# A change to a kernel

A Trainium2 kernel in raw Bass. Each change is traced through the code before it is run; then its result is given, and at the end why.

## The inputs

The reference program's inputs, by name, type and shape:

~~~text
x: float32 [64, 256, 256]
ctx_1024: float32 [64, 77, 256]
mask_BxSxS2_ik0: int32 [64, 256, 77]
g_xattn: float32 [1]
g_ffn: float32 [1]
L0_xattn_W: float32 [256, 256]
L0_xattn_b: float32 [256]
L0_ffn_weight: float32 [256, 256]
~~~

## The kernel

This version passes the check below.

~~~python
from contextlib import ExitStack
import concourse.bass as bass
from concourse import mybir
F32 = mybir.dt.float32
F32R = mybir.dt.float32r
I32 = mybir.dt.int32
ALU = mybir.AluOpType
ACT = mybir.ActivationFunctionType
AX = mybir.AxisListType
P = 128
R = 4
EPS = 1e-5
NEG = -1e9
DMA = 16
def flamingo_block(nc: bass.Bass, x: bass.AP, ctx: bass.AP, mask: bass.AP, g_xattn: bass.AP,
                   g_ffn: bass.AP, w_q: bass.AP, b_q: bass.AP, w_ffn: bass.AP, out: bass.AP):
    NB, S, D = x.shape
    K = ctx.shape[1]
    T = S // P
    C = D // P
    assert T == 2 and C == 2 and K <= P and NB % R == 0 and R * K <= 512 and T * D <= 512
    x_rows = x.rearrange("b (p j) d -> b p j d", j=T)
    out_rows = out.rearrange("b (p j) d -> b p j d", j=T)
    mask_rows = mask.rearrange("b (p j) k -> b p j k", j=T)
    ctx_keys = ctx.rearrange("b k d -> k b d")
    with ExitStack() as stack:
        def sb(name, shape, dt=F32):
            return stack.enter_context(nc.sbuf_tensor(name, shape, dt))
        def ps(name, shape):
            return stack.enter_context(nc.psum_tensor(name, shape, F32))
        def sem(name):
            return stack.enter_context(nc.semaphore(name))
        ident = sb("ident", [P, P])
        wq_raw = sb("wq_raw", [P, C, D])
        wq_c = sb("wq_c", [P, C, D])
        wf_raw = sb("wf_raw", [P, C, D])
        wf_pos = sb("wf_pos", [P, C, D])
        wf_sign = sb("wf_sign", [P, C, D])
        wf_c = sb("wf_c", [P, C, D])
        wf_t = sb("wf_t", [P, C, D], F32R)
        row_sum = sb("row_sum", [P, 2 * C])
        row_mean = sb("row_mean", [P, 2 * C])
        bq_col = sb("bq_col", [P, C])
        g_raw = sb("g_raw", [P, 2])
        g_tanh = sb("g_tanh", [P, 2])
        gate_attn = sb("gate_attn", [P, T])
        gate_ffn = sb("gate_ffn", [P, T])
        minus_half = sb("minus_half", [P, T])
        eps = sb("eps", [P, T])
        x_in = sb("x_in", [P, R, T, D])
        mask_in = sb("mask_in", [P, R, T, K], I32)
        ctx_v = sb("ctx_v", [K, R, D])
        ctx_q = sb("ctx_q", [K, R, D])
        ctx_t = sb("ctx_t", [P, C, R, K])
        m_sb = sb("m_sb", [P, C, R, K])
        nb_ctx = sb("nb_ctx", [K, R])
        xs = sb("xs", [P, 2, T, D])
        x_t = sb("x_t", [P, 2, C, S])
        l_t = sb("l_t", [K, 2, S])
        neg_mask = sb("neg_mask", [P, 2, T, K])
        neg_l = sb("neg_l", [P, 2, T, K])
        neg_max = sb("neg_max", [P, R, T])
        prob = sb("prob", [P, 2, T, K])
        prob_sum = sb("prob_sum", [P, R, T])
        recip = sb("recip", [P, R, T])
        c1 = sb("c1", [P, R, T])
        p_t = sb("p_t", [K, 2, S])
        x1 = sb("x1", [P, R, T, D])
        x1_hi = sb("x1_hi", [P, 2, C, S], F32R)
        x1_lo = sb("x1_lo", [P, 2, C, S], F32R)
        st1 = sb("st1", [P, 2, T, 6])
        mv1 = sb("mv1", [P, R, T, 2])
        ve1 = sb("ve1", [P, R, T])
        rstd1 = sb("rstd1", [P, R, T])
        st2 = sb("st2", [P, 2, T, 6])
        mv2 = sb("mv2", [P, R, T, 2])
        ve2 = sb("ve2", [P, R, T])
        rstd2 = sb("rstd2", [P, R, T])
        c2 = sb("c2", [P, R, T])
        y = sb("y", [P, R, T, D])
        xt_ps = ps("xt_ps", [P, C, S])
        ctx_ps = ps("ctx_ps", [P, 512])
        lt_ps = ps("lt_ps", [P, 512])
        row_ps = ps("row_ps", [P, 512])
        pt_ps = ps("pt_ps", [P, 512])
        pv_ps = ps("pv_ps", [P, T, D])
        x1t_ps = ps("x1t_ps", [P, C, S])
        ffn_ps = ps("ffn_ps", [P, T, D])
        const_loaded = sem("const_loaded")
        ident_ready = sem("ident_ready")
        half_ready = sem("half_ready")
        gate_ready = sem("gate_ready")
        tanh_ready = sem("tanh_ready")
        prep_step = sem("prep_step")
        wq_ready = sem("wq_ready")
        wf_ready = sem("wf_ready")
        wft_psum = sem("wft_psum")
        wft_ready = sem("wft_ready")
        x_loaded = [sem(f"x_loaded{r}") for r in range(R)]
        mask_loaded = [sem(f"mask_loaded{r}") for r in range(R)]
        ctxv_loaded = [sem(f"ctxv_loaded{r}") for r in range(R)]
        ctxq_loaded = sem("ctxq_loaded")
        y_stored = [sem(f"y_stored{r}") for r in range(R)]
        stats1_part = sem("stats1_part")
        stats1_done = sem("stats1_done")
        ve1_done = sem("ve1_done")
        rstd1_done = sem("rstd1_done")
        xs_done = sem("xs_done")
        negmask_done = sem("negmask_done")
        xt_psum = sem("xt_psum")
        xt_done = sem("xt_done")
        lt_psum = sem("lt_psum")
        lt_done = sem("lt_done")
        row_psum = sem("row_psum")
        logits_done = sem("logits_done")
        exp_done = sem("exp_done")
        pt_psum = sem("pt_psum")
        pt_done = sem("pt_done")
        recip_done = sem("recip_done")
        c1_done = sem("c1_done")
        pv_psum = sem("pv_psum")
        x1_done = sem("x1_done")
        stats2_part = sem("stats2_part")
        stats2_done = sem("stats2_done")
        ve2_done = sem("ve2_done")
        rstd2_done = sem("rstd2_done")
        c2_done = sem("c2_done")
        x1t_psum = sem("x1t_psum")
        hi_done = sem("hi_done")
        lo_done = sem("lo_done")
        ffn_psum = sem("ffn_psum")
        y_done = sem("y_done")
        ctx_psum = sem("ctx_psum")
        ctx_done = sem("ctx_done")
        def at_least(eng, s, value):
            if not isinstance(value, int) or value > 0:
                eng.wait_ge(s, value)
        def landed(t0, n):
            return t0 * (DMA // R) + DMA * (n // R + 1)
        def exists(t0, n):
            return not isinstance(t0, int) or 0 <= t0 + n < NB
        FIRST = R
        LAST = NB - R
        END = NB + 3
        def pipeline(eng, slot):
            for t in range(FIRST):
                slot(t - t % R, t % R)
            with eng.Fori(FIRST // R, LAST // R) as group:
                for r in range(R):
                    slot(group * R, r)
            for t in range(LAST, END):
                slot(t - t % R, t % R)
        block = stack.enter_context(nc.Block())
        @block.sync
        def _(sp):
            def load(t0, n):
                i = n % R
                sp.dma_start(x_in[:, i], x_rows[t0 + n]).then_inc(x_loaded[i], DMA)
                sp.dma_start(mask_in[:, i], mask_rows[t0 + n]).then_inc(mask_loaded[i], DMA)
                sp.dma_start(ctx_v[:, i], ctx_keys[:, t0 + n]).then_inc(ctxv_loaded[i], DMA)
            sp.dma_start(ctx_q[:], ctx_keys[:, 0:R]).then_inc(ctxq_loaded, DMA)
            sp.dma_start(wq_raw[:], w_q.rearrange("(c p) i -> p c i", c=C)).then_inc(const_loaded, DMA)
            sp.dma_start(x_in[:, 0], x_rows[0]).then_inc(x_loaded[0], DMA)
            sp.dma_start(bq_col[:], b_q.rearrange("(c p) -> p c", c=C),
                         allow_slow_non_contiguous=True).then_inc(const_loaded, DMA)
            sp.dma_start(g_raw[:, 0:1], g_xattn.partition_broadcast(P)).then_inc(const_loaded, DMA)
            sp.dma_start(g_raw[:, 1:2], g_ffn.partition_broadcast(P)).then_inc(const_loaded, DMA)
            sp.dma_start(wf_raw[:], w_ffn.rearrange("(c p) i -> p c i", c=C)).then_inc(const_loaded, DMA)
            sp.dma_start(mask_in[:, 0], mask_rows[0]).then_inc(mask_loaded[0], DMA)
            sp.dma_start(ctx_v[:, 0], ctx_keys[:, 0]).then_inc(ctxv_loaded[0], DMA)
            for n in range(1, R - 1):
                load(0, n)
            def slot(t0, r):
                t = t0 + r
                if r == 0 and exists(t0, R):
                    sp.wait_ge(ctx_psum, t + 2)
                    sp.dma_start(ctx_q[:], ctx_keys[:, bass.ds(t0 + R, R)]).then_inc(ctxq_loaded, DMA)
                if exists(t0, r - 3):
                    i = (r - 3) % R
                    at_least(sp, y_done, t - 2)
                    sp.dma_start(out_rows[t - 3], y[:, i]).then_inc(y_stored[i], DMA)
                if exists(t0, r + 3):
                    at_least(sp, x1_done, t)
                    at_least(sp, pv_psum, t)
                    at_least(sp, negmask_done, t)
                    load(t0, r + 3)
            pipeline(sp, slot)
            for i in range(R):
                sp.wait_ge(y_stored[i], DMA * (NB // R))
        @block.gpsimd
        def _(pool):
            pool.memset(ident[:], 0.0).then_inc(ident_ready, 1)
            pool.memset(minus_half[:], -0.5).then_inc(half_ready, 1)
            pool.memset(eps[:], EPS).then_inc(half_ready, 1)
            pool.wait_ge(ident_ready, 1)
            pool.affine_select(out=ident[:], in_=ident[:], compare_op=ALU.not_equal, fill=1.0, base=0,
                               pattern=[[-1, P]], channel_multiplier=1).then_inc(ident_ready, 1)
            pool.wait_ge(half_ready, 2)
            def add_eps(mv, ve, i, k, stats, ve_done):
                pool.wait_ge(stats, k)
                pool.tensor_tensor(ve[:, i], mv[:, i, :, 1], eps[:], ALU.add).then_inc(ve_done, 1)
            def power(ve, res, i, k, ve_done, res_done):
                pool.wait_ge(ve_done, k)
                pool.tensor_tensor(res[:, i], ve[:, i], minus_half[:], ALU.pow).then_inc(res_done, 1)
            def negmask(n):
                pool.tensor_scalar(neg_mask[:, n % 2], mask_in[:, n % R], -1.0, NEG, ALU.add,
                                   ALU.mult).then_inc(negmask_done, 1)
            add_eps(mv1, ve1, 0, 1, stats1_done, ve1_done)
            power(ve1, rstd1, 0, 1, ve1_done, rstd1_done)
            add_eps(mv1, ve1, 1, 2, stats1_done, ve1_done)
            power(ve1, rstd1, 1, 2, ve1_done, rstd1_done)
            pool.wait_ge(mask_loaded[0], DMA)
            negmask(0)
            pool.wait_ge(gate_ready, 2)
            def slot(t0, r):
                t = t0 + r
                if exists(t0, r + 1):
                    at_least(pool, logits_done, t)
                    pool.wait_ge(mask_loaded[(r + 1) % R], landed(t0, r + 1))
                if exists(t0, r + 1) and exists(t0, r - 1):
                    add_eps(mv1, ve1, (r + 1) % R, t + 2, stats1_done, ve1_done)
                if exists(t0, r + 1):
                    negmask(r + 1)
                if exists(t0, r + 1) and exists(t0, r - 1):
                    power(ve1, rstd1, (r + 1) % R, t + 2, ve1_done, rstd1_done)
                if exists(t0, r - 2):
                    i = (r - 2) % R
                    add_eps(mv2, ve2, i, t - 1, stats2_done, ve2_done)
                    power(ve2, rstd2, i, t - 1, ve2_done, rstd2_done)
                    pool.wait_ge(rstd2_done, t - 1)
                    pool.tensor_tensor(c2[:, i], rstd2[:, i], gate_ffn[:], ALU.mult).then_inc(c2_done, 1)
            pipeline(pool, slot)
        @block.scalar
        def _(act):
            def scale_rows(t0, n):
                i = n % R
                act.wait_ge(rstd1_done, t0 + n + 1)
                act.wait_ge(x_loaded[i], landed(t0, n))
                at_least(act, xt_psum, t0 + n - 1)
                for j in range(T):
                    ins = act.activation(xs[:, n % 2, j], x_in[:, i, j], ACT.Copy,
                                         scale=rstd1[:, i, j:j + 1])
                ins.then_inc(xs_done, 1)
            def keys_step(half, count):
                act.wait_ge(ctx_psum, count)
                act.activation(ctx_t[:, :, 2 * half:2 * half + 2, :],
                               ctx_ps[:, 0:C * 2 * K].rearrange("p (c b k) -> p c b k", c=C, b=2),
                               ACT.Copy).then_inc(ctx_done, 1)
            def m_step(c, count):
                act.wait_ge(ctx_psum, count)
                if c == 0:
                    act.activation(nb_ctx[:], ctx_ps[0:K, R * K:R * K + R], ACT.Copy, scale=-1.0)
                act.activation(m_sb[:, c], ctx_ps[:, 0:R * K].rearrange("p (b k) -> p b k", b=R),
                               ACT.Copy).then_inc(ctx_done, 1)
            act.wait_ge(const_loaded, 5 * DMA)
            act.activation(g_tanh[:], g_raw[:], ACT.Tanh).then_inc(tanh_ready, 1)
            keys_step(0, 1)
            keys_step(1, 2)
            m_step(0, 3)
            scale_rows(0, 0)
            act.wait_ge(wft_psum, 1)
            act.activation(wf_t[:], ffn_ps[:], ACT.Copy).then_inc(wft_ready, 1)
            def slot(t0, r):
                t = t0 + r
                if exists(t0, r):
                    act.wait_ge(xt_psum, t + 1)
                    at_least(act, lt_psum, t - 1)
                    act.activation(x_t[:, r % 2], xt_ps[:], ACT.Copy).then_inc(xt_done, 1)
                if r == 0 and exists(t0, r):
                    m_step(1, t + 4)
                if r in (1, 2) and exists(t0, R):
                    keys_step(r - 1, t + 4)
                if exists(t0, r - 1):
                    act.wait_ge(pt_psum, t)
                    at_least(act, pv_psum, t - 2)
                    act.activation(p_t[:, (r - 1) % 2], pt_ps[0:K, 0:S], ACT.Copy).then_inc(pt_done, 1)
                if exists(t0, r - 2):
                    act.wait_ge(x1t_psum, t - 1)
                    at_least(act, ffn_psum, t - 3)
                    act.activation(x1_hi[:, r % 2], x1t_ps[:], ACT.Copy).then_inc(hi_done, 1)
                if exists(t0, r):
                    act.wait_ge(lt_psum, t + 1)
                    at_least(act, row_psum, t - 1)
                    act.activation(l_t[:, r % 2], lt_ps[0:K, 0:S], ACT.Identity, scale=-1.0,
                                   bias=nb_ctx[:, r:r + 1]).then_inc(lt_done, 1)
                if exists(t0, r + 1):
                    scale_rows(t0, r + 1)
                if r == 3 and exists(t0, R):
                    m_step(0, t + 4)
                if exists(t0, r):
                    act.wait_ge(logits_done, t + 1)
                    at_least(act, pt_psum, t - 1)
                    for j in range(T):
                        ins = act.activation(prob[:, r % 2, j], neg_l[:, r % 2, j], ACT.Exp, scale=-1.0,
                                             bias=neg_max[:, r, j:j + 1],
                                             accum_out=prob_sum[:, r, j:j + 1])
                    ins.then_inc(exp_done, 1)
            pipeline(act, slot)
        @block.vector
        def _(dve):
            def moments(src, st, i, n, part):
                for j in range(T):
                    ins = dve.bn_stats(st[:, n % 2, j], src[:, i, j])
                ins.then_inc(part, 1)
            def combine(st, mv, i, n, done):
                for j in range(T):
                    ins = dve.bn_aggr(mv[:, i, j], st[:, n % 2, j])
                ins.then_inc(done, 1)
            def stats1(n):
                dve.wait_ge(x_loaded[n], DMA)
                moments(x_in, st1, n, n, stats1_part)
                dve.wait_ge(stats1_part, n + 1)
                combine(st1, mv1, n, n, stats1_done)
            step = [0]
            def prepared(ins):
                step[0] += 1
                ins.then_inc(prep_step, 1)
                return step[0]
            dve.wait_ge(const_loaded, 5 * DMA)
            dve.wait_ge(prep_step, prepared(dve.tensor_reduce(row_sum[:, 0:C], wq_raw[:], AX.X, ALU.add)))
            dve.wait_ge(prep_step, prepared(dve.tensor_scalar(row_mean[:, 0:C], row_sum[:, 0:C], 1.0 / D,
                                                              None, ALU.mult)))
            for c in range(C):
                ins = dve.tensor_scalar(wq_c[:, c], wq_raw[:, c], row_mean[:, c:c + 1], None, ALU.subtract)
            ins.then_inc(wq_ready, 1)
            stats1(0)
            stats1(1)
            dve.wait_ge(prep_step, prepared(dve.tensor_scalar(wf_pos[:], wf_raw[:], 0.0, None, ALU.is_gt)))
            dve.wait_ge(prep_step, prepared(dve.tensor_scalar(wf_sign[:], wf_raw[:], 0.0, None, ALU.is_lt)))
            dve.wait_ge(prep_step, prepared(dve.tensor_tensor(wf_sign[:], wf_pos[:], wf_sign[:],
                                                              ALU.subtract)))
            dve.wait_ge(prep_step, prepared(dve.tensor_reduce(row_sum[:, C:2 * C], wf_sign[:], AX.X, ALU.add)))
            dve.wait_ge(prep_step, prepared(dve.tensor_scalar(row_mean[:, C:2 * C], row_sum[:, C:2 * C],
                                                              1.0 / D, None, ALU.mult)))
            for c in range(C):
                ins = dve.tensor_scalar(wf_c[:, c], wf_sign[:, c], row_mean[:, C + c:C + c + 1], None,
                                        ALU.subtract)
            ins.then_inc(wf_ready, 1)
            dve.wait_ge(tanh_ready, 1)
            for j in range(T):
                dve.tensor_copy(gate_attn[:, j:j + 1], g_tanh[:, 0:1])
                ins = dve.tensor_copy(gate_ffn[:, j:j + 1], g_tanh[:, 1:2])
                ins.then_inc(gate_ready, 1)
            def slot(t0, r):
                t = t0 + r
                if exists(t0, r + 1) and exists(t0, r - 1):
                    dve.wait_ge(stats1_part, t + 2)
                if exists(t0, r - 3):
                    i = (r - 3) % R
                    dve.wait_ge(ffn_psum, t - 2)
                    dve.wait_ge(c2_done, t - 2)
                    if exists(t0, r - 7):
                        dve.wait_ge(y_stored[i], landed(t0, r - 7))
                    for j in range(T):
                        ins = dve.scalar_tensor_tensor(out=y[:, i, j], in0=ffn_ps[:, j],
                                                       scalar=c2[:, i, j:j + 1], in1=x1[:, i, j],
                                                       op0=ALU.mult, op1=ALU.add)
                    ins.then_inc(y_done, 1)
                if exists(t0, r + 1) and exists(t0, r - 1):
                    combine(st1, mv1, (r + 1) % R, r + 1, stats1_done)
                if exists(t0, r - 2):
                    dve.wait_ge(x1_done, t - 1)
                    moments(x1, st2, (r - 2) % R, r, stats2_part)
                if exists(t0, r - 1):
                    i = (r - 1) % R
                    dve.wait_ge(exp_done, t)
                    dve.reciprocal(recip[:, i], prob_sum[:, i]).then_inc(recip_done, 1)
                if exists(t0, r - 2):
                    dve.wait_ge(stats2_part, t - 1)
                    dve.wait_ge(hi_done, t - 1)
                    dve.tensor_tensor(x1_lo[:, r % 2], x1t_ps[:], x1_hi[:, r % 2].bitcast(F32),
                                      ALU.subtract).then_inc(lo_done, 1)
                    combine(st2, mv2, (r - 2) % R, r, stats2_done)
                if exists(t0, r):
                    dve.wait_ge(row_psum, t + 1)
                    dve.wait_ge(negmask_done, t + 1)
                    at_least(dve, exp_done, t - 1)
                if exists(t0, r - 1):
                    i = (r - 1) % R
                    dve.wait_ge(recip_done, t)
                    dve.tensor_tensor(c1[:, i], recip[:, i], gate_attn[:], ALU.mult).then_inc(c1_done, 1)
                if exists(t0, r):
                    for j in range(T):
                        ins = dve.tensor_tensor_reduce(out=neg_l[:, r % 2, j],
                                                       in0=row_ps[:, j * K:(j + 1) * K],
                                                       in1=neg_mask[:, r % 2, j], scale=1.0, scalar=3.0e38,
                                                       op0=ALU.add, op1=ALU.min,
                                                       accum_out=neg_max[:, r, j:j + 1])
                    ins.then_inc(logits_done, 1)
                if exists(t0, r - 1):
                    i = (r - 1) % R
                    dve.wait_ge(pv_psum, t)
                    dve.wait_ge(c1_done, t)
                    for j in range(T):
                        ins = dve.scalar_tensor_tensor(out=x1[:, i, j], in0=pv_ps[:, j],
                                                       scalar=c1[:, i, j:j + 1], in1=x_in[:, i, j],
                                                       op0=ALU.mult, op1=ALU.add)
                    ins.then_inc(x1_done, 1)
                if exists(t0, r + 2):
                    dve.wait_ge(x_loaded[(r + 2) % R], landed(t0, r + 2))
                    moments(x_in, st1, (r + 2) % R, r, stats1_part)
            pipeline(dve, slot)
        @block.tensor
        def _(pe):
            def keys_step(half, count):
                at_least(pe, ctx_done, count - 1)
                for c in range(C):
                    for b in range(2):
                        at = (c * 2 + b) * K
                        ins = pe.transpose(ctx_ps[:, at:at + K],
                                           ctx_q[:, 2 * half + b, c * P:(c + 1) * P], ident[0:K, 0:K])
                ins.then_inc(ctx_psum, 1)
            def m_step(c, count):
                pe.wait_ge(ctx_done, count - 1)
                if c == 0:
                    for b in range(R):
                        for o in range(C):
                            pe.matmul(ctx_ps[0:K, R * K + b:R * K + b + 1], ctx_t[:, o, b],
                                      bq_col[:, o:o + 1], start=(o == 0), stop=(o == C - 1))
                for o in range(C):
                    ins = pe.matmul(ctx_ps[:, 0:R * K], wq_c[:, o, c * P:(c + 1) * P],
                                    ctx_t[:, o].rearrange("p b k -> p (b k)"),
                                    start=(o == 0), stop=(o == C - 1))
                ins.then_inc(ctx_psum, 1)
            pe.wait_ge(ident_ready, 2)
            pe.wait_ge(ctxq_loaded, DMA)
            keys_step(0, 1)
            keys_step(1, 2)
            pe.wait_ge(const_loaded, 5 * DMA)
            pe.wait_ge(wq_ready, 1)
            m_step(0, 3)
            pe.wait_ge(wf_ready, 1)
            for i in range(C):
                for o in range(C):
                    ins = pe.transpose(ffn_ps[:, i, o * P:(o + 1) * P], wf_c[:, o, i * P:(i + 1) * P],
                                       ident[:])
            ins.then_inc(wft_psum, 1)
            pe.wait_ge(wft_ready, 1)
            def slot(t0, r):
                t = t0 + r
                if exists(t0, r):
                    pe.wait_ge(xs_done, t + 1)
                    at_least(pe, xt_done, t)
                    for c in range(C):
                        for j in range(T):
                            ins = pe.transpose(xt_ps[:, c, j * P:(j + 1) * P],
                                               xs[:, r % 2, j, c * P:(c + 1) * P], ident[:])
                    ins.then_inc(xt_psum, 1)
                if r == 0 and exists(t0, r):
                    m_step(1, t + 4)
                if r in (1, 2) and exists(t0, R):
                    pe.wait_ge(ctxq_loaded, landed(t0, R))
                    keys_step(r - 1, t + 4)
                if exists(t0, r - 1):
                    pe.wait_ge(exp_done, t)
                    at_least(pe, pt_done, t - 1)
                    for j in range(T):
                        ins = pe.transpose(pt_ps[0:K, j * P:(j + 1) * P], prob[:, (r - 1) % 2, j], ident[:])
                    ins.then_inc(pt_psum, 1)
                if exists(t0, r - 2):
                    pe.wait_ge(x1_done, t - 1)
                    at_least(pe, lo_done, t - 2)
                    for c in range(C):
                        for j in range(T):
                            ins = pe.transpose(x1t_ps[:, c, j * P:(j + 1) * P],
                                               x1[:, (r - 2) % R, j, c * P:(c + 1) * P], ident[:])
                    ins.then_inc(x1t_psum, 1)
                if exists(t0, r):
                    pe.wait_ge(xt_done, t + 1)
                    if r == 0:
                        pe.wait_ge(ctx_done, t + 4)
                    at_least(pe, lt_done, t)
                    for c in range(C):
                        ins = pe.matmul(lt_ps[0:K, 0:S], m_sb[:, c, r], x_t[:, r % 2, c],
                                        start=(c == 0), stop=(c == C - 1))
                    ins.then_inc(lt_psum, 1)
                if exists(t0, r - 1):
                    i = (r - 1) % R
                    pe.wait_ge(pt_done, t)
                    pe.wait_ge(ctxv_loaded[i], landed(t0, r - 1))
                    at_least(pe, x1_done, t - 1)
                    for j in range(T):
                        ins = pe.matmul(pv_ps[:, j], p_t[:, (r - 1) % 2, j * P:(j + 1) * P], ctx_v[:, i],
                                        start=True, stop=True)
                    ins.then_inc(pv_psum, 1)
                if exists(t0, r):
                    pe.wait_ge(lt_done, t + 1)
                    at_least(pe, logits_done, t)
                    for j in range(T):
                        ins = pe.transpose(row_ps[:, j * K:(j + 1) * K], l_t[:, r % 2, j * P:(j + 1) * P],
                                           ident[0:K, 0:K])
                    ins.then_inc(row_psum, 1)
                if r == 3 and exists(t0, R):
                    m_step(0, t + 4)
                if exists(t0, r - 2):
                    pe.wait_ge(lo_done, t - 1)
                    at_least(pe, y_done, t - 2)
                    for j in range(T):
                        for n, part in enumerate((x1_hi, x1_lo)):
                            for c in range(C):
                                ins = pe.matmul(ffn_ps[:, j], part[:, r % 2, c, j * P:(j + 1) * P],
                                                wf_t[:, c], start=(n == 0 and c == 0),
                                                stop=(n == 1 and c == C - 1))
                    ins.then_inc(ffn_psum, 1)
            pipeline(pe, slot)
_INS = ["x", "ctx_1024", "mask_BxSxS2_ik0", "g_xattn", "g_ffn", "L0_xattn_W", "L0_xattn_b", "L0_ffn_weight"]
def kernel(**inputs):
    import numpy as _np
    import concourse.bacc as _bacc
    from concourse import mybir as _mybir
    from concourse.bass_utils import run_bass_kernel_spmd as _run
    nc = _bacc.Bacc("TRN2", target_bir_lowering=False, num_devices=1)
    arrays, args = {}, []
    for name in _INS:
        a = _np.ascontiguousarray(inputs[name])
        arrays[f"in_{name}_dram"] = a
        args.append(nc.dram_tensor(f"in_{name}_dram", a.shape, _mybir.dt.from_np(a.dtype), kind="ExternalInput").ap())
    out = nc.dram_tensor("out_0_dram", inputs["x"].shape, _mybir.dt.float32, kind="ExternalOutput").ap()
    flamingo_block(nc, *args, out)
    r = _run(nc, [arrays], core_ids=[0])
    return r.results[0]["out_0_dram"]
~~~

## The check

Each version is built for the chip and then run in the instruction-level simulator with its race detector on. The run must end, and the outputs must be finite and agree with the reference within bounds. A version can fail by a data race, a semaphore race, a deadlock, NaN or inf, wrong values, a read of memory that it has not written, or a refusal by the build. The simulator fills memory that was never written with NaN and refuses most reads of bytes that still belong to an earlier tile.

## Change 1, to the kernel above

~~~diff
--- before.py
+++ after.py
@@ -47,13 +47,13 @@
         gate_ffn = sb("gate_ffn", [P, T])
         minus_half = sb("minus_half", [P, T])
         eps = sb("eps", [P, T])
+        one = sb("one", [P, T])
         x_in = sb("x_in", [P, R, T, D])
         mask_in = sb("mask_in", [P, R, T, K], I32)
         ctx_v = sb("ctx_v", [K, R, D])
         ctx_q = sb("ctx_q", [K, R, D])
-        ctx_t = sb("ctx_t", [P, C, R, K])
+        ctx_t = sb("ctx_t", [P, C, 2, K])
         m_sb = sb("m_sb", [P, C, R, K])
-        nb_ctx = sb("nb_ctx", [K, R])
         xs = sb("xs", [P, 2, T, D])
         x_t = sb("x_t", [P, 2, C, S])
         l_t = sb("l_t", [K, 2, S])
@@ -72,11 +72,14 @@
         mv1 = sb("mv1", [P, R, T, 2])
         ve1 = sb("ve1", [P, R, T])
         rstd1 = sb("rstd1", [P, R, T])
+        mr1 = sb("mr1", [P, R, T])
+        shift1 = sb("shift1", [P, R, T])
         st2 = sb("st2", [P, 2, T, 6])
         mv2 = sb("mv2", [P, R, T, 2])
         ve2 = sb("ve2", [P, R, T])
         rstd2 = sb("rstd2", [P, R, T])
         c2 = sb("c2", [P, R, T])
+        ffn_scaled = sb("ffn_scaled", [P, 2, D])
         y = sb("y", [P, R, T, D])
         xt_ps = ps("xt_ps", [P, C, S])
         ctx_ps = ps("ctx_ps", [P, 512])
@@ -99,12 +102,14 @@
         x_loaded = [sem(f"x_loaded{r}") for r in range(R)]
         mask_loaded = [sem(f"mask_loaded{r}") for r in range(R)]
         ctxv_loaded = [sem(f"ctxv_loaded{r}") for r in range(R)]
-        ctxq_loaded = sem("ctxq_loaded")
+        ctxq_loaded = [sem(f"ctxq_loaded{h}") for h in range(R // 2)]
         y_stored = [sem(f"y_stored{r}") for r in range(R)]
         stats1_part = sem("stats1_part")
         stats1_done = sem("stats1_done")
         ve1_done = sem("ve1_done")
         rstd1_done = sem("rstd1_done")
+        mr1_done = sem("mr1_done")
+        shift1_done = sem("shift1_done")
         xs_done = sem("xs_done")
         negmask_done = sem("negmask_done")
         xt_psum = sem("xt_psum")
@@ -129,7 +134,9 @@
         hi_done = sem("hi_done")
         lo_done = sem("lo_done")
         ffn_psum = sem("ffn_psum")
+        ffn_scaled_done = sem("ffn_scaled_done")
         y_done = sem("y_done")
+        y_last_done = sem("y_last_done")
         ctx_psum = sem("ctx_psum")
         ctx_done = sem("ctx_done")
         def at_least(eng, s, value):
@@ -158,7 +165,7 @@
                 sp.dma_start(x_in[:, i], x_rows[t0 + n]).then_inc(x_loaded[i], DMA)
                 sp.dma_start(mask_in[:, i], mask_rows[t0 + n]).then_inc(mask_loaded[i], DMA)
                 sp.dma_start(ctx_v[:, i], ctx_keys[:, t0 + n]).then_inc(ctxv_loaded[i], DMA)
-            sp.dma_start(ctx_q[:], ctx_keys[:, 0:R]).then_inc(ctxq_loaded, DMA)
+            sp.dma_start(ctx_q[:, 0:2], ctx_keys[:, 0:2]).then_inc(ctxq_loaded[0], DMA)
             sp.dma_start(wq_raw[:], w_q.rearrange("(c p) i -> p c i", c=C)).then_inc(const_loaded, DMA)
             sp.dma_start(x_in[:, 0], x_rows[0]).then_inc(x_loaded[0], DMA)
             sp.dma_start(bq_col[:], b_q.rearrange("(c p) -> p c", c=C),
@@ -168,16 +175,19 @@
             sp.dma_start(wf_raw[:], w_ffn.rearrange("(c p) i -> p c i", c=C)).then_inc(const_loaded, DMA)
             sp.dma_start(mask_in[:, 0], mask_rows[0]).then_inc(mask_loaded[0], DMA)
             sp.dma_start(ctx_v[:, 0], ctx_keys[:, 0]).then_inc(ctxv_loaded[0], DMA)
-            for n in range(1, R - 1):
-                load(0, n)
+            load(0, 1)
+            sp.dma_start(ctx_q[:, 2:4], ctx_keys[:, 2:4]).then_inc(ctxq_loaded[1], DMA)
+            load(0, 2)
             def slot(t0, r):
                 t = t0 + r
-                if r == 0 and exists(t0, R):
-                    sp.wait_ge(ctx_psum, t + 2)
-                    sp.dma_start(ctx_q[:], ctx_keys[:, bass.ds(t0 + R, R)]).then_inc(ctxq_loaded, DMA)
+                if r % 2 == 0 and exists(t0, r + 4):
+                    sp.wait_ge(ctx_psum, 2 * t + 1)
+                    sp.dma_start(ctx_q[:, r:r + 2],
+                                 ctx_keys[:, bass.ds(t + 4, 2)]).then_inc(ctxq_loaded[r // 2], DMA)
                 if exists(t0, r - 3):
                     i = (r - 3) % R
                     at_least(sp, y_done, t - 2)
+                    at_least(sp, y_last_done, t - 2)
                     sp.dma_start(out_rows[t - 3], y[:, i]).then_inc(y_stored[i], DMA)
                 if exists(t0, r + 3):
                     at_least(sp, x1_done, t)
@@ -192,10 +202,11 @@
             pool.memset(ident[:], 0.0).then_inc(ident_ready, 1)
             pool.memset(minus_half[:], -0.5).then_inc(half_ready, 1)
             pool.memset(eps[:], EPS).then_inc(half_ready, 1)
+            pool.memset(one[:], 1.0).then_inc(half_ready, 1)
             pool.wait_ge(ident_ready, 1)
             pool.affine_select(out=ident[:], in_=ident[:], compare_op=ALU.not_equal, fill=1.0, base=0,
                                pattern=[[-1, P]], channel_multiplier=1).then_inc(ident_ready, 1)
-            pool.wait_ge(half_ready, 2)
+            pool.wait_ge(half_ready, 3)
             def add_eps(mv, ve, i, k, stats, ve_done):
                 pool.wait_ge(stats, k)
                 pool.tensor_tensor(ve[:, i], mv[:, i, :, 1], eps[:], ALU.add).then_inc(ve_done, 1)
@@ -205,58 +216,67 @@
             def negmask(n):
                 pool.tensor_scalar(neg_mask[:, n % 2], mask_in[:, n % R], -1.0, NEG, ALU.add,
                                    ALU.mult).then_inc(negmask_done, 1)
-            add_eps(mv1, ve1, 0, 1, stats1_done, ve1_done)
-            power(ve1, rstd1, 0, 1, ve1_done, rstd1_done)
-            add_eps(mv1, ve1, 1, 2, stats1_done, ve1_done)
-            power(ve1, rstd1, 1, 2, ve1_done, rstd1_done)
+            def shift(i, k):
+                pool.wait_ge(rstd1_done, k)
+                pool.tensor_tensor(mr1[:, i], mv1[:, i, :, 0], rstd1[:, i], ALU.mult).then_inc(mr1_done, 1)
+                pool.wait_ge(mr1_done, k)
+                pool.tensor_tensor(shift1[:, i], one[:], mr1[:, i], ALU.subtract).then_inc(shift1_done, 1)
+            for n in range(2):
+                add_eps(mv1, ve1, n, n + 1, stats1_done, ve1_done)
+                power(ve1, rstd1, n, n + 1, ve1_done, rstd1_done)
+                shift(n, n + 1)
             pool.wait_ge(mask_loaded[0], DMA)
             negmask(0)
             pool.wait_ge(gate_ready, 2)
             def slot(t0, r):
                 t = t0 + r
-                if exists(t0, r + 1):
-                    at_least(pool, logits_done, t)
-                    pool.wait_ge(mask_loaded[(r + 1) % R], landed(t0, r + 1))
                 if exists(t0, r + 1) and exists(t0, r - 1):
                     add_eps(mv1, ve1, (r + 1) % R, t + 2, stats1_done, ve1_done)
-                if exists(t0, r + 1):
-                    negmask(r + 1)
-                if exists(t0, r + 1) and exists(t0, r - 1):
                     power(ve1, rstd1, (r + 1) % R, t + 2, ve1_done, rstd1_done)
+                    shift((r + 1) % R, t + 2)
+                if exists(t0, r - 3):
+                    i = (r - 3) % R
+                    pool.wait_ge(ffn_scaled_done, t - 2)
+                    if exists(t0, r - 7):
+                        pool.wait_ge(y_stored[i], landed(t0, r - 7))
+                    pool.tensor_tensor(y[:, i, T - 1], ffn_scaled[:, (r - 3) % 2], x1[:, i, T - 1],
+                                       ALU.add).then_inc(y_last_done, 1)
                 if exists(t0, r - 2):
                     i = (r - 2) % R
                     add_eps(mv2, ve2, i, t - 1, stats2_done, ve2_done)
                     power(ve2, rstd2, i, t - 1, ve2_done, rstd2_done)
                     pool.wait_ge(rstd2_done, t - 1)
                     pool.tensor_tensor(c2[:, i], rstd2[:, i], gate_ffn[:], ALU.mult).then_inc(c2_done, 1)
+                if exists(t0, r + 1):
+                    pool.wait_ge(mask_loaded[(r + 1) % R], landed(t0, r + 1))
+                    at_least(pool, logits_done, t)
+                    negmask(r + 1)
             pipeline(pool, slot)
         @block.scalar
         def _(act):
             def scale_rows(t0, n):
                 i = n % R
-                act.wait_ge(rstd1_done, t0 + n + 1)
+                act.wait_ge(shift1_done, t0 + n + 1)
                 act.wait_ge(x_loaded[i], landed(t0, n))
                 at_least(act, xt_psum, t0 + n - 1)
                 for j in range(T):
-                    ins = act.activation(xs[:, n % 2, j], x_in[:, i, j], ACT.Copy,
-                                         scale=rstd1[:, i, j:j + 1])
+                    ins = act.activation(xs[:, n % 2, j], x_in[:, i, j], ACT.Identity,
+                                         scale=rstd1[:, i, j:j + 1], bias=shift1[:, i, j:j + 1])
                 ins.then_inc(xs_done, 1)
-            def keys_step(half, count):
+            def keys_step(count):
                 act.wait_ge(ctx_psum, count)
-                act.activation(ctx_t[:, :, 2 * half:2 * half + 2, :],
-                               ctx_ps[:, 0:C * 2 * K].rearrange("p (c b k) -> p c b k", c=C, b=2),
+                act.activation(ctx_t[:], ctx_ps[:, 0:C * 2 * K].rearrange("p (c b k) -> p c b k", c=C, b=2),
                                ACT.Copy).then_inc(ctx_done, 1)
-            def m_step(c, count):
+            def m_step(c, pair, count):
                 act.wait_ge(ctx_psum, count)
-                if c == 0:
-                    act.activation(nb_ctx[:], ctx_ps[0:K, R * K:R * K + R], ACT.Copy, scale=-1.0)
-                act.activation(m_sb[:, c], ctx_ps[:, 0:R * K].rearrange("p (b k) -> p b k", b=R),
-                               ACT.Copy).then_inc(ctx_done, 1)
+                act.activation(m_sb[:, c, 2 * pair:2 * pair + 2],
+                               ctx_ps[:, 0:2 * K].rearrange("p (b k) -> p b k", b=2),
+                               ACT.Copy).then_inc(ctx_done, c + 1)
             act.wait_ge(const_loaded, 5 * DMA)
             act.activation(g_tanh[:], g_raw[:], ACT.Tanh).then_inc(tanh_ready, 1)
-            keys_step(0, 1)
-            keys_step(1, 2)
-            m_step(0, 3)
+            keys_step(1)
+            m_step(0, 0, 2)
+            m_step(1, 0, 4)
             scale_rows(0, 0)
             act.wait_ge(wft_psum, 1)
             act.activation(wf_t[:], ffn_ps[:], ACT.Copy).then_inc(wft_ready, 1)
@@ -266,10 +286,10 @@
                     act.wait_ge(xt_psum, t + 1)
                     at_least(act, lt_psum, t - 1)
                     act.activation(x_t[:, r % 2], xt_ps[:], ACT.Copy).then_inc(xt_done, 1)
-                if r == 0 and exists(t0, r):
-                    m_step(1, t + 4)
-                if r in (1, 2) and exists(t0, R):
-                    keys_step(r - 1, t + 4)
+                if r % 2 == 0 and exists(t0, r + 2):
+                    keys_step(2 * t + 5)
+                if r % 2 == 1 and exists(t0, r + 1):
+                    m_step(1, (r // 2 + 1) % 2, 2 * t + 6)
                 if exists(t0, r - 1):
                     act.wait_ge(pt_psum, t)
                     at_least(act, pv_psum, t - 2)
@@ -278,15 +298,21 @@
                     act.wait_ge(x1t_psum, t - 1)
                     at_least(act, ffn_psum, t - 3)
                     act.activation(x1_hi[:, r % 2], x1t_ps[:], ACT.Copy).then_inc(hi_done, 1)
+                if exists(t0, r - 3):
+                    act.wait_ge(c2_done, t - 2)
+                    act.wait_ge(ffn_psum, t - 2)
+                    at_least(act, y_last_done, t - 4)
+                    act.activation(ffn_scaled[:, (r - 3) % 2], ffn_ps[:, T - 1], ACT.Copy,
+                                   scale=c2[:, (r - 3) % R, T - 1:T]).then_inc(ffn_scaled_done, 1)
                 if exists(t0, r):
                     act.wait_ge(lt_psum, t + 1)
                     at_least(act, row_psum, t - 1)
-                    act.activation(l_t[:, r % 2], lt_ps[0:K, 0:S], ACT.Identity, scale=-1.0,
-                                   bias=nb_ctx[:, r:r + 1]).then_inc(lt_done, 1)
+                    act.activation(l_t[:, r % 2], lt_ps[0:K, 0:S], ACT.Copy,
+                                   scale=-1.0).then_inc(lt_done, 1)
                 if exists(t0, r + 1):
                     scale_rows(t0, r + 1)
-                if r == 3 and exists(t0, R):
-                    m_step(0, t + 4)
+                if r % 2 == 0 and exists(t0, r + 2):
+                    m_step(0, (r // 2 + 1) % 2, 2 * t + 6)
                 if exists(t0, r):
                     act.wait_ge(logits_done, t + 1)
                     at_least(act, pt_psum, t - 1)
@@ -318,6 +344,8 @@
                 return step[0]
             dve.wait_ge(const_loaded, 5 * DMA)
             dve.wait_ge(prep_step, prepared(dve.tensor_reduce(row_sum[:, 0:C], wq_raw[:], AX.X, ALU.add)))
+            dve.wait_ge(prep_step, prepared(dve.tensor_tensor(row_sum[:, 0:C], row_sum[:, 0:C], bq_col[:],
+                                                              ALU.subtract)))
             dve.wait_ge(prep_step, prepared(dve.tensor_scalar(row_mean[:, 0:C], row_sum[:, 0:C], 1.0 / D,
                                                               None, ALU.mult)))
             for c in range(C):
@@ -345,26 +373,25 @@
                 t = t0 + r
                 if exists(t0, r + 1) and exists(t0, r - 1):
                     dve.wait_ge(stats1_part, t + 2)
+                if exists(t0, r - 1):
+                    dve.wait_ge(exp_done, t)
+                    dve.reciprocal(recip[:, (r - 1) % R], prob_sum[:, (r - 1) % R]).then_inc(recip_done, 1)
+                if exists(t0, r + 1) and exists(t0, r - 1):
+                    combine(st1, mv1, (r + 1) % R, r + 1, stats1_done)
                 if exists(t0, r - 3):
                     i = (r - 3) % R
                     dve.wait_ge(ffn_psum, t - 2)
                     dve.wait_ge(c2_done, t - 2)
                     if exists(t0, r - 7):
                         dve.wait_ge(y_stored[i], landed(t0, r - 7))
-                    for j in range(T):
+                    for j in range(T - 1):
                         ins = dve.scalar_tensor_tensor(out=y[:, i, j], in0=ffn_ps[:, j],
                                                        scalar=c2[:, i, j:j + 1], in1=x1[:, i, j],
                                                        op0=ALU.mult, op1=ALU.add)
                     ins.then_inc(y_done, 1)
-                if exists(t0, r + 1) and exists(t0, r - 1):
-                    combine(st1, mv1, (r + 1) % R, r + 1, stats1_done)
                 if exists(t0, r - 2):
                     dve.wait_ge(x1_done, t - 1)
                     moments(x1, st2, (r - 2) % R, r, stats2_part)
-                if exists(t0, r - 1):
-                    i = (r - 1) % R
-                    dve.wait_ge(exp_done, t)
-                    dve.reciprocal(recip[:, i], prob_sum[:, i]).then_inc(recip_done, 1)
                 if exists(t0, r - 2):
                     dve.wait_ge(stats2_part, t - 1)
                     dve.wait_ge(hi_done, t - 1)
@@ -391,6 +418,7 @@
                     i = (r - 1) % R
                     dve.wait_ge(pv_psum, t)
                     dve.wait_ge(c1_done, t)
+                    at_least(dve, y_last_done, t - 4)
                     for j in range(T):
                         ins = dve.scalar_tensor_tensor(out=x1[:, i, j], in0=pv_ps[:, j],
                                                        scalar=c1[:, i, j:j + 1], in1=x_in[:, i, j],
@@ -402,33 +430,28 @@
             pipeline(dve, slot)
         @block.tensor
         def _(pe):
-            def keys_step(half, count):
+            def keys_step(pair, count):
                 at_least(pe, ctx_done, count - 1)
                 for c in range(C):
                     for b in range(2):
                         at = (c * 2 + b) * K
                         ins = pe.transpose(ctx_ps[:, at:at + K],
-                                           ctx_q[:, 2 * half + b, c * P:(c + 1) * P], ident[0:K, 0:K])
+                                           ctx_q[:, 2 * pair + b, c * P:(c + 1) * P], ident[0:K, 0:K])
                 ins.then_inc(ctx_psum, 1)
             def m_step(c, count):
-                pe.wait_ge(ctx_done, count - 1)
-                if c == 0:
-                    for b in range(R):
-                        for o in range(C):
-                            pe.matmul(ctx_ps[0:K, R * K + b:R * K + b + 1], ctx_t[:, o, b],
-                                      bq_col[:, o:o + 1], start=(o == 0), stop=(o == C - 1))
+                pe.wait_ge(ctx_done, count)
                 for o in range(C):
-                    ins = pe.matmul(ctx_ps[:, 0:R * K], wq_c[:, o, c * P:(c + 1) * P],
+                    ins = pe.matmul(ctx_ps[:, 0:2 * K], wq_c[:, o, c * P:(c + 1) * P],
                                     ctx_t[:, o].rearrange("p b k -> p (b k)"),
                                     start=(o == 0), stop=(o == C - 1))
-                ins.then_inc(ctx_psum, 1)
+                ins.then_inc(ctx_psum, c + 1)
             pe.wait_ge(ident_ready, 2)
-            pe.wait_ge(ctxq_loaded, DMA)
+            pe.wait_ge(ctxq_loaded[0], DMA)
             keys_step(0, 1)
-            keys_step(1, 2)
             pe.wait_ge(const_loaded, 5 * DMA)
             pe.wait_ge(wq_ready, 1)
-            m_step(0, 3)
+            m_step(0, 1)
+            m_step(1, 2)
             pe.wait_ge(wf_ready, 1)
             for i in range(C):
                 for o in range(C):
@@ -446,11 +469,11 @@
                             ins = pe.transpose(xt_ps[:, c, j * P:(j + 1) * P],
                                                xs[:, r % 2, j, c * P:(c + 1) * P], ident[:])
                     ins.then_inc(xt_psum, 1)
-                if r == 0 and exists(t0, r):
-                    m_step(1, t + 4)
-                if r in (1, 2) and exists(t0, R):
-                    pe.wait_ge(ctxq_loaded, landed(t0, R))
-                    keys_step(r - 1, t + 4)
+                if r % 2 == 0 and exists(t0, r + 2):
+                    pe.wait_ge(ctxq_loaded[(r // 2 + 1) % 2], landed(t0, r + 2))
+                    keys_step((r // 2 + 1) % 2, 2 * t + 5)
+                if r % 2 == 1 and exists(t0, r + 1):
+                    m_step(1, 2 * t + 4)
                 if exists(t0, r - 1):
                     pe.wait_ge(exp_done, t)
                     at_least(pe, pt_done, t - 1)
@@ -467,8 +490,8 @@
                     ins.then_inc(x1t_psum, 1)
                 if exists(t0, r):
                     pe.wait_ge(xt_done, t + 1)
-                    if r == 0:
-                        pe.wait_ge(ctx_done, t + 4)
+                    if r % 2 == 0:
+                        pe.wait_ge(ctx_done, 2 * t + 4)
                     at_least(pe, lt_done, t)
                     for c in range(C):
                         ins = pe.matmul(lt_ps[0:K, 0:S], m_sb[:, c, r], x_t[:, r % 2, c],
@@ -490,11 +513,12 @@
                         ins = pe.transpose(row_ps[:, j * K:(j + 1) * K], l_t[:, r % 2, j * P:(j + 1) * P],
                                            ident[0:K, 0:K])
                     ins.then_inc(row_psum, 1)
-                if r == 3 and exists(t0, R):
-                    m_step(0, t + 4)
+                if r % 2 == 0 and exists(t0, r + 2):
+                    m_step(0, 2 * t + 5)
                 if exists(t0, r - 2):
                     pe.wait_ge(lo_done, t - 1)
                     at_least(pe, y_done, t - 2)
+                    at_least(pe, ffn_scaled_done, t - 2)
                     for j in range(T):
                         for n, part in enumerate((x1_hi, x1_lo)):
                             for c in range(C):
~~~

### Trace

1. Hunks in order.
- New SBUF `one`, `mr1`, `shift1`, `ffn_scaled` [P,2,D]; `ctx_t` shrinks to two batches; `nb_ctx` goes.
- `ctxq_loaded` becomes two semaphores; new `mr1_done`, `shift1_done`, `ffn_scaled_done`, `y_last_done`.
- SP: `ctx_q` loaded in pairs behind `ctx_psum >= 2t+1`; the store also waits on `y_last_done`.
- Pool: memset of `one`, `half_ready` 3, `shift`, the add into `y[:, i, T-1]`, `negmask` moved last.
- ACT: `xs` gets a bias; `keys_step` and `m_step` per pair, `ctx_done` by `c + 1`; new read of `ffn_ps[:, T-1]`; `l_t` loses its bias.
- DVE: `bq_col` subtracted from `row_sum`; reciprocal and `combine` moved ahead of `y`; `y` only for `j = 0`; `x1` write waits on `y_last_done`.
- PE: pair schedule on `ctx_ps`, bias matmuls gone, `ctx_psum` by `c + 1`; the FFN matmul waits on `ffn_scaled_done`.

2. Counts on `ctx_psum` and `ctx_done`. Prologue: keys gives 1, `m_step(0,1)` waits `ctx_done >= 1` and gives 2, `m_step(1,2)` waits 2 and gives 4. ACT waits 1, 2, 4 and leaves `ctx_done` at 1, 2, 4. Slot 0: PE keys waits `ctx_done >= 4`, gives 5; ACT waits 5; PE `m_step(0, 5)` gives 6; ACT waits 6. Slot 1: PE `m_step(1, 6)` waits 6, gives 8; ACT waits `2*1+6 = 8`. Slot 2: keys waits 8, gives 9. The handshake alternates strictly, so each wait is met by one increment only, and no waited value is skipped by a jump of two. The ends match: even t needs `t+2 < NB`, odd t needs `t+1 < NB`, last at NB-4 and NB-3.

3. `m_sb` pairs. Slot 0 and 1 write pair 1 (batches 2, 3); slot 2 and 3 write pair 0 (batches 4, 5). The logits matmul at t=2 waits `ctx_done >= 8`, the write of slot 1; at t=3 the earlier wait covers it. Overwrite: ACT `m_step(0, 0, 10)` at slot 2 waits `ctx_psum >= 10`, raised by a PE matmul issued after the logits matmuls of slots 0 and 1. The Trainium skill, TensorE: Matmul & The Clock Gate, states that matmuls end in program order, which closes the reuse. `ctx_t` is rewritten at `ctx_psum >= 9`, after the matmuls that read it gave 8.

4. `ctx_q`. At t=0 SP waits `ctx_psum >= 1` (pair 0 transposed) and reloads `[0:2]`; at t=2 it waits 5 (pair 1 transposed in slot 0); at t=4 it waits 9. PE waits `landed(t0, r+2)`: t=0 gives 16 on semaphore 1, t=2 gives 32 on semaphore 0, t=4 gives `16 + 16 = 32` on semaphore 1. One DMA per semaphore is in flight at a time, because the next is issued only after the transposes behind the previous wait.

5. Values. `xs = x*rstd + 1 - mean*rstd`, and `wq_c = W - (rowsum - b)/D`. The normalised row sums to zero over the D inputs, so that part gives `xn·W`. The constant 1 gives `rowsum - (rowsum - b) = b`. The logits keep their bias. `mr1`, `shift1` are each written behind a wait; `one` is covered by `half_ready >= 3`; `bq_col` by `const_loaded >= 5*DMA`. All new Pool operands are SBUF.

6. `ffn_scaled` and the Pool add. ACT at slot t writes half `(t-3)%2` for batch t-3 after `y_last_done >= t-4`, the Pool read of batch t-5 in that half. Pool reads after `ffn_scaled_done >= t-2`. `x1` of batch t-3 is ordered through `x1_done`, PE, `ffn_psum`, ACT. DVE overwrites that `x1` slot (batch t-1 over t-5) after `y_last_done >= t-4`. The store waits for both halves of `y`. These close.

7. Deadlock? ACT slot t needs `c2_done >= t-2` from Pool slot t-1, which precedes `negmask` there. Pool slot t needs `stats1_done >= t+2` from the early DVE slot t, which needs `exp_done >= t` from ACT slot t-1. ACT `scale_rows` needs `shift1_done >= t+2`, first in Pool slot t. Pool's final `negmask` needs `logits_done >= t` from DVE slot t-1. No cycle is found.

8. The bank of `ffn_ps`. `ffn_ps = ps("ffn_ps", [P, T, D])` with `T * D <= 512`. With D = C·P = 256, the tensor is 512 fp32, 2048 bytes per partition. Each of the eight PSUM tensors is 2048 bytes, and eight fill 16 KiB, so `ffn_ps` is exactly one bank. `ffn_ps[:, 0]` is bytes 0–1023 and `ffn_ps[:, 1]` bytes 1024–2047 of that bank, on all 128 partitions.

9. Are the two readers ordered? At slot 3, for batch 0, DVE reads `in0=ffn_ps[:, j]`, j=0, after `ffn_psum >= 1` and `c2_done >= 1`. ACT reads `ffn_ps[:, T - 1]` after `c2_done >= 1` and `ffn_psum >= 1`. `y_done` is waited on by SP and PE only; `ffn_scaled_done` by Pool and PE only.
- ACT after DVE? ACT's other waits before its read in slot 3: `xt_psum >= 4`, `lt_psum >= 2`, `ctx_psum >= 12`, `pt_psum >= 3`, `pv_psum >= 1`, `x1t_psum >= 2`. The last comes from PE after `x1_done >= 2` and `lo_done >= 1`, both from DVE slot 2. None depends on the `y` instruction of DVE slot 3.
- DVE after ACT? DVE's waits before `y` in slot 3: `stats1_part >= 5` and `exp_done >= 3`, the end of ACT slot 2. `c2_done >= 1` is Pool slot 2. None follows ACT's read in slot 3.
Both reads are released by the same FFN matmul group, the last instructions of PE slot 2, and nothing orders them.

10. The Trainium skill, PSUM — Partial Sum Buffer, states that any two different engines on one bank and quadrant collide, ScalarE read with VectorE read included, and whether or not the columns are disjoint; the rule is to guard by bank, not address. The only pair of this kind in the earlier code, on `x1t_ps`, is serialised by `dve.wait_ge(hi_done, t - 1)`. The new pair on `ffn_ps` has no such line. This is a PSUM bank conflict, repeated for every batch.

11. Remaining places. Pool reads `mv1` slot n twice now; DVE rewrites it four batches later behind `exp_done`, which follows `scale_rows` and so `shift1_done`. The reciprocal keeps its `exp_done` wait. The removed bias matmuls took no wait with them. SBUF growth is about 2 KiB. `Identity` with pointer scale and bias is a form the skill lists for ACTIVATE.

12. Weighing. Counts, reuse, values and progress close. One fault remains: the ScalarE read of `ffn_ps[:, 1]` and the VectorE read of `ffn_ps[:, 0]` share a bank with no ordering semaphore, first at slot 3. The residual doubt is whether the detector reports a read against a read at disjoint columns. The forecast is a failure by bank conflict.

Verdict before the run: it fails with a data race (chance of passing: 17 in 100).

### Result

The version failed with a data race.

~~~text
PsumBankConflict: PSUM bank conflict (core 0): Activation READ(ffn_ps) and the earlier DVE READ(ffn_ps) both use PSUM bank 7, partitions 0-31, and nothing orders them: the earlier instruction is DVE instruction #63 and engine Activation is only synchronized with DVE instructions through #57.
Prior Instruction I-1011 : DVE TensorScalarPtr wait:S[c2_done]>=1 out=[dt.float32@y_set:[[2048, 128], [1, 256]]] in=[dt.float32@ffn_ps_set:[[512, 128], [1, 256]], dt.float32@c2_set:[[8, 128], [1, 1]], dt.float32@x1_set:[[2048, 128], [1, 256]]] op0=AluOpType.mult reverse0=False op1=AluOpType.add reverse1=False apply_transpose=False is_tensor_scalar_addr=False is_scalar_tensor_tensor=True is_tensor_tensor_scan=False negate_second_output=False  update:S[y_done]++1
Current Instruction I-612 : ACT Activation wait:S[ffn_psum]>=1 out=[dt.float32@ffn_scaled_set:[[512, 128], [1, 256]]] in=[dt.float32@ffn_ps_set+256:[[512, 128], [1, 256]], 0, dt.float32@c2_set+1:[[8, 128], [1, 1]], 0] func=ActivationFunctionType.Copy  update:S[ffn_scaled_done]++1
~~~

## Trying a fix

Steps 8 to 10 found this fault. Activation I-612 is the new `ffn_scaled` read at offset 256 of bank 7; DVE #63, I-1011, is the `y` read at offset 0. Activation's knowledge ends at DVE #57. A repair that keeps the two readers on one bank must give them an order.

~~~diff
--- before.py
+++ after.py
@@ -302,4 +302,5 @@
                     act.wait_ge(c2_done, t - 2)
                     act.wait_ge(ffn_psum, t - 2)
+                    act.wait_ge(y_done, t - 2)
                     at_least(act, y_last_done, t - 4)
                     act.activation(ffn_scaled[:, (r - 3) % 2], ffn_ps[:, T - 1], ACT.Copy,
~~~

`y_done` reaches t-2 when DVE slot t has read batch t-3, so ScalarE reads the bank afterwards; PE still waits for both readers. The new risk is a cycle, but that `y` needs only `exp_done >= t` from ACT slot t-1, `c2_done` from Pool slot t-1, the previous FFN group and an old store. The counts match in the tail. A second hidden fault stays possible, though the pair schedule and buffer reuse recount cleanly. Chance of passing: 90 in 100.

The patched version passed the check.

The run confirms that `act.wait_ge(y_done, t - 2)` orders the pair and that no cycle or hidden fault shows; it was not run on a chip. The patch cures the fault and gives up the overlap of the two reads; ScalarE's later work in the slot now also stands behind DVE's `y`. No other place needs mending. In the forecast, "needs only" is too narrow: `dve.wait_ge(stats1_part, t + 2)` also stands before `y`, and DVE itself raised it in slot t-1.

## Why change 1 failed

The rule comes from the Trainium skill, PSUM — Partial Sum Buffer: two engines must not touch one bank and quadrant at once, even read against read and on disjoint columns. Before the change, DVE alone read both halves of `ffn_ps` in the loop. A chip would be harmed whenever the reads overlap: the page reports error status 1004 and wrong data for colliding readers (not run on a chip for this kernel).

The trace in hindsight. Steps 8 to 10 decided it.

Step 10 has one false phrase: "The only pair of this kind in the earlier code, on `x1t_ps`". ScalarE also read `ffn_ps[:]` in the prologue, into `wf_t`. That read is ordered before DVE's reads through `wft_ready`, PE and `ffn_psum`. Step 11's SBUF growth of about 2 KiB counts only the new tensors, 2120 bytes per partition; it leaves out the 16·K bytes that `ctx_t` gives back and the 16 of `nb_ctx`, so the net growth is smaller.

The doubt of step 12 is settled: the detector reports a read against a read on disjoint columns of one bank. The trace named no second fault, and the patched version showed none.

To carry over. When a change splits the evacuation of one PSUM tensor between ScalarE and VectorE, compute whether the slices share a 2 KiB bank and quadrant. If they do, look for an order between the two readers, by a semaphore from one to the other or by a chain of waits through other engines, since a common wait on the producing matmul does not order them. The same holds for any two of TensorE, ScalarE and VectorE on one bank and quadrant, writes included.
